# A change to a kernel

A Trainium2 kernel in raw Bass. Each change is traced through the code before it is run; then its result is given, and at the end why.

## The inputs

The reference program's inputs, by name, type and shape:

~~~text
dense_ctx: float32 [512, 16]
ids: int32 [512, 32]
tbl_0: float32 [1000, 16]
tbl_1: float32 [1250, 16]
tbl_2: float32 [1000, 16]
tbl_3: float32 [125000, 16]
tbl_4: float32 [1000, 16]
tbl_5: float32 [1000, 16]
tbl_6: float32 [125000, 16]
tbl_7: float32 [12500, 16]
tbl_8: float32 [1250, 16]
tbl_9: float32 [1000, 16]
tbl_10: float32 [12500, 16]
tbl_11: float32 [125000, 16]
tbl_12: float32 [1000, 16]
tbl_13: float32 [12500, 16]
tbl_14: float32 [12500, 16]
tbl_15: float32 [12500, 16]
tbl_16: float32 [12500, 16]
tbl_17: float32 [1250, 16]
tbl_18: float32 [1000, 16]
tbl_19: float32 [1250, 16]
tbl_20: float32 [1000, 16]
tbl_21: float32 [1250, 16]
tbl_22: float32 [125000, 16]
tbl_23: float32 [1000, 16]
tbl_24: float32 [1000, 16]
tbl_25: float32 [1000, 16]
tbl_26: float32 [1250, 16]
tbl_27: float32 [12500, 16]
tbl_28: float32 [12500, 16]
tbl_29: float32 [12500, 16]
tbl_30: float32 [1250, 16]
tbl_31: float32 [125000, 16]
W_top1: float32 [272, 512]
b_top1: float32 [512]
W_top2: float32 [512, 256]
b_top2: float32 [256]
W_top3: float32 [256, 1]
L0_rec_W0: float32 [128, 1024]
L0_rec_b0: float32 [128]
L0_rec_W1: float32 [128, 2048]
L0_rec_b1: float32 [128]
L0_rec_W2: float32 [128, 2048]
L0_rec_b2: float32 [128]
~~~

## The kernel

This version passes the check below.

~~~python
from contextlib import ExitStack
from dataclasses import dataclass
import concourse.bass as bass
from concourse import mybir
P = 128
FIELDS, EMBED, BATCH = 32, 16, 512
HALF = 64
ROWS = 32
CHUNKS = BATCH // ROWS
N = ROWS * EMBED
GATHERS = FIELDS * ROWS // P
GROUP = 4
TILES = FIELDS * HALF // P
GROUPS = TILES // GROUP
ROT = FIELDS // 2
Z_SLOTS, PAIR_SLOTS = 3, 5
W_LOTS = 2 + 2 * GROUPS
X_LOT = 4
SUM_AT = 3
X2_AT = 2
L0_AT = 2
X0_LOADS, SMALL, TOPS = GROUP + 2, 2, 3
GATHERS_FIRST = 6
GATHERS_AT = (0, 0, 0, 0, 3, 0, 1, 3, 1)
FIRST = 2
TURNS = (CHUNKS - 4 - FIRST + 1) // 2
F32 = mybir.dt.float32
F32R = mybir.dt.float32r
I32 = mybir.dt.int32
U32 = mybir.dt.uint32
ALU = mybir.AluOpType
ACT = mybir.ActivationFunctionType
AX = mybir.AxisListType
assert N == 512 and TILES == 16 and GROUPS == 4
@dataclass(frozen=True)
class Pair:
    layer: int
    chunk: int
    k: int
    i: int
    group: int
    by: str
    count: int
    split: int
@dataclass(frozen=True)
class Step:
    layer: int
    chunk: int
    k: int
    group: int
    pairs: tuple
    def by(self, *engines):
        return [pair for pair in self.pairs if pair.by in engines]
EXTRA = lambda c, layer, k: EX.get(c, EXC).get((layer, k), 'tensor')
EXC, EX, BV = {(2, 2): 'vector'}, {}, ((2, 2),)
def hands(c, layer, k):
    if layer == 0:
        return "vector", "vector"
    return EXTRA(c, layer, k), "vector" if (layer, k) in BV else "pool"
def plan():
    counts = {"group": 0, "tensor": 0, "vector": 0, "pool": 0, "split": 0}
    def step(c, layer, chunk, k):
        pairs = []
        for i, by in enumerate(hands(c, layer, k)):
            pairs.append(Pair(layer, chunk, k, i, counts["group"], by, counts[by], counts["split"]))
            counts[by] += 1
            counts["split"] += by != "tensor"
        counts["group"] += 1
        return Step(layer, chunk, k, pairs[0].group, tuple(pairs))
    start, iterations = step(-1, 0, 0, 0), []
    for c in range(CHUNKS + 1):
        layer1, layer0, layer2 = [[(layer, chunk, k) for k in range(GROUPS if layer else 1) if 0 <= chunk < CHUNKS]
                                  for layer, chunk in ((1, c), (0, c + 1), (2, c - 1))]
        order = layer1 + layer0 + layer2 if c else layer1[:L0_AT] + layer0 + layer1[L0_AT:]
        iterations.append([step(c, *of) for of in order])
    return start, iterations
def lateness():
    steps = [(c, step) for c, iteration in enumerate(PLAN) for step in iteration]
    due = [[] for _ in range(len(steps) + 1)]
    for place, (c, step) in enumerate(steps):
        for pair in step.by("vector", "pool"):
            due[place + (0 if c == 0 and step.layer == 0 else 1 if step.layer else 1 + pair.i)].append(pair)
    behind = [[sorted(due[place], key=lambda pair: pair.split) for place, (of, _) in enumerate(steps) if of == c]
              for c in range(len(PLAN))]
    return behind, due[-1]
START, PLAN = plan()
BEHIND, LEFT = lateness()
BY_GROUP = {step.group: step for steps in PLAN for step in steps} | {0: START}
ORDER = list(START.pairs)
for steps, behind in zip(PLAN, BEHIND):
    for step, pairs in zip(steps, behind):
        ORDER += step.by("tensor") + pairs
ORDER += LEFT
OPENS = {(pair.layer, pair.chunk): pair for pair in reversed(ORDER)}
CLOSES = {(pair.layer, pair.chunk): pair for pair in ORDER}
TURN = {by: sum(pair.by == by for steps in PLAN[FIRST:FIRST + 2] for step in steps for pair in step.pairs)
        for by in ("tensor", "vector", "pool")}
TURN["split"] = TURN["vector"] + TURN["pool"]
TURN["group"] = 2 * (2 * GROUPS + 1)
RUNS = -(-TURN["split"] // PAIR_SLOTS)
SLOT_ORDER = [slot for run in range(RUNS) for slot in range(TURN["split"] // RUNS + (run < TURN["split"] % RUNS))]
def slot_of(split):
    return SLOT_ORDER[(split - PLAN[FIRST][0].pairs[1].split) % TURN["split"]]
def last_in_slot(split):
    return max((other for other in range(split) if slot_of(other) == slot_of(split)), default=None)
assert TURN["group"] % Z_SLOTS == 0
for before, then in zip(PLAN[FIRST - 1][-Z_SLOTS:], PLAN[FIRST + 1][-Z_SLOTS:]):
    assert [pair.by for pair in before.pairs] == [pair.by for pair in then.pairs]
for n in range(2):
    begins, ends = PLAN[FIRST][0].pairs[n], PLAN[FIRST + 2 * TURNS][0].pairs[n]
    assert ends.split - begins.split == TURNS * TURN["split"] and ends.group - begins.group == TURNS * TURN["group"]
def split_weights(u):
    return (0, GROUP, 0) if u == 0 else (GROUP + 2 * (u - 2), 2, 2 * P)
def flat(tiles):
    return tiles.rearrange("p t o -> p (t o)")
def dlrm_tower(nc, idx_in, row0_in, ident_in, signs_in, columns_in, table, dense, w_cin, w_top1, w_top2, out):
    with ExitStack() as ctx:
        def sb(name, shape, dt=F32):
            return ctx.enter_context(nc.sbuf_tensor(name, shape, dt))
        def psum(name):
            return ctx.enter_context(nc.psum_tensor(name, [P, N], F32))
        def sem(name):
            return ctx.enter_context(nc.semaphore(name))
        x_dram = nc.dram_tensor("x_scratch", (2, 2 * FIELDS, N), F32, kind="Internal").ap()
        idx = sb("idx", [P, CHUNKS * GATHERS], I32)
        row0 = sb("row0", [P, CHUNKS * GATHERS], I32)
        rows_all = sb("rows_all", [P, CHUNKS * GATHERS], I32)
        rows_now = sb("rows_now", [P, 2, GATHERS], I32)
        ident = sb("ident", [P, P])
        signs = sb("signs", [P, 2])
        gathered = sb("gathered", [P, 2, GATHERS, EMBED])
        x_t = sb("x_t", [P, P])
        x_pair = sb("x_pair", [P, 2, TILES, N])
        x_rep = sb("x_rep", [P, N])
        x_rot = sb("x_rot", [P, GROUP, N])
        x_half = sb("x_half", [P, N])
        z = sb("z", [P, Z_SLOTS, GROUP, N])
        z_high = sb("z_high", [P, PAIR_SLOTS, 2, N], F32R)
        z_low = sb("z_low", [P, PAIR_SLOTS, 2, N], F32R)
        zl_full = sb("zl_full", [P, N])
        zl_high = sb("zl_high", [P, N], F32R)
        zl_parts = sb("zl_parts", [P, N], F32R)
        w_direct = sb("w_direct", [P, TILES, P])
        w_high = sb("w_high", [P, GROUP + TILES, P], F32R)
        w_low = sb("w_low", [P, GROUP + TILES, P], F32R)
        we_high = sb("we_high", [P, TILES, P], F32R)
        we_low = sb("we_low", [P, TILES, P], F32R)
        wl_high = sb("wl_high", [P, P], F32R)
        wl_parts = sb("wl_parts", [P, P], F32R)
        columns = sb("columns", [P, 11])
        bias, bt1, bt2, wt3 = columns[:, 0:3], columns[:, 3:7], columns[:, 7:9], columns[:, 9:11]
        kept01 = sb("kept01", [P, 2, N])
        kept2 = sb("kept2", [P, N])
        sum01 = sb("sum01", [P, BATCH])
        sum2 = sb("sum2", [P, BATCH])
        dense_rows = sb("dense_rows", [P, BATCH // P, EMBED])
        dense_t = sb("dense_t", [EMBED, BATCH])
        result = sb("result", [P, BATCH // P])
        hid1 = x_pair[:, 0, 0:4, :]
        hid2 = x_pair[:, 0, 4:6, :]
        wt1 = x_pair[:, 0, 6:8, :]
        wt1_dense = x_pair[0:EMBED, 0, 8, :]
        wt2 = flat(x_pair[:, 0, 9:11, :]).rearrange("p (k n) -> p k n", k=4)
        w_sym = flat(z[:, 1])[:, 0:(GROUP + 1) * P].rearrange("p (t f i) -> p t f i", t=GROUP + 1, f=FIELDS)
        w_raw = [x_pair[:, 1, 4 * i:4 * i + 4, :].rearrange("p t n -> p (t n)") for i in range(4)]
        w0_wide = w_raw[2].rearrange("p (f g) -> p f g", f=FIELDS)
        w0_tall = w_raw[3].rearrange("p (f g) -> p f g", g=FIELDS)
        acc0, acc1, acc2 = psum("acc0"), psum("acc1"), psum("acc2")
        h1 = psum("h1")
        h2 = [psum("h2_even"), psum("h2_odd")]
        x_bank = psum("x_bank")
        spare = psum("spare")
        w_bank = [spare, h2[1]]
        out_bank = [acc2, h1]
        top_bank = [h1, h2[0], x_bank, spare]
        idx_here, w0_here, w1_here, w2_here = sem("idx_here"), sem("w0_here"), sem("w1_here"), sem("w2_here")
        ident_here, small_here, top_here = sem("ident_here"), sem("small_here"), sem("top_here")
        wide_made = sem("wide_made")
        rows_made, rows_copied = sem("rows_made"), sem("rows_copied")
        sym_made, w_turned, w_rounded, w_ready = sem("sym_made"), sem("w_turned"), sem("w_rounded"), sem("w_ready")
        w_copied, extra_rounded, extra_ready = sem("w_copied"), sem("extra_rounded"), sem("extra_ready")
        dense_here, dense_turned, dense_ready = sem("dense_here"), sem("dense_turned"), sem("dense_ready")
        gather_done = [sem("gather_even"), sem("gather_odd")]
        x_turned, x_copied, x_stored, x0_here = sem("x_turned"), sem("x_copied"), sem("x_stored"), sem("x0_here")
        start_here = [sem(f"start_here_{j}") for j in range(GROUP + 1)]
        xp_here = [[sem(f"xp_here_{b}_{k}") for k in range(GROUPS)] for b in range(2)]
        start_made, z_made, last_made = sem("start_made"), sem("z_made"), sem("last_made")
        high_made, last_high = sem("high_made"), sem("last_high")
        low_dve, low_pool, last_parts = sem("low_dve"), sem("low_pool"), sem("last_parts")
        pairs_used, direct_used = sem("pairs_used"), sem("direct_used")
        h1_ready, h2_ready = sem("h1_ready"), sem("h2_ready")
        kept0_out, kept1_out, kept2_out = sem("kept0_out"), sem("kept1_out"), sem("kept2_out")
        sum01_made, sum2_made = sem("sum01_made"), sem("sum2_made")
        top1_done, hid1_ready = sem("top1_done"), sem("hid1_ready")
        top2_done, hid2_ready, top3_done = sem("top2_done"), sem("hid2_ready"), sem("top3_done")
        half_result = sem("half_result")
        result_ready, out_stored = sem("result_ready"), sem("out_stored")
        def acc_of(layer, chunk):
            return {(1, 0): spare, (2, CHUNKS - 1): acc1}.get((layer, chunk), (acc0, acc1, acc2)[layer])
        def at(first, per_iteration, turn):
            return first if turn is None else first + turn * (2 * per_iteration)
        def nth(first, kind, turn):
            return first if turn is None else first + turn * TURN[kind]
        def all_iterations(eng, iteration):
            for c in range(FIRST):
                iteration(c, None)
            with eng.Fori(0, TURNS) as turn:
                iteration(FIRST, turn)
                iteration(FIRST + 1, turn)
            for c in range(FIRST + 2 * TURNS, CHUNKS + 1):
                iteration(c, None)
        def products_of(pair):
            return z[:, pair.group % Z_SLOTS, 2 * pair.i:2 * pair.i + 2]
        block = ctx.enter_context(nc.Block())
        @block.sync
        def _(sp):
            sp.dma_start(idx[:], idx_in).then_inc(idx_here, 16)
            sp.dma_start(row0[:], row0_in).then_inc(idx_here, 16)
            w0 = w_cin[0].rearrange("o (f g) -> o f g", g=FIELDS)
            for half in range(2):
                sp.dma_start(w0_tall[:, half * FIELDS:(half + 1) * FIELDS, :], w0).then_inc(w0_here, 16)
            sp.dma_start(w_raw[0], w_cin[1]).then_inc(w1_here, 16)
            sp.dma_start(w_raw[1], w_cin[2]).then_inc(w2_here, 16)
            def store_x(c, turn):
                sp.wait_ge(x_copied, at(c + 1, 1, turn))
                for half in range(2):
                    rows = x_dram[c % 2, half * FIELDS:(half + 1) * FIELDS, :]
                    sp.dma_start(rows.rearrange("(q j) (e b) -> (j e) q b", j=GATHERS, b=ROWS),
                                 x_t[:].rearrange("p (q b) -> p q b", b=ROWS)).then_inc(x_stored, 16)
            def load_x0(c, turn):
                sp.wait_ge(x_stored, at(32 * (c + 1), 32, turn))
                x = x_dram[c % 2]
                wide = [FIELDS, GROUP, N]
                here = start_here if c == 0 else [x0_here] * (GROUP + 1)
                sp.dma_start(x_rep[:], x[0:FIELDS].unsqueeze(1).to_broadcast(wide)).then_inc(here[0], 16)
                for j in range(GROUP):
                    rotated = bass.AP(x.tensor, x.offset + GROUP * j * N, [[N, FIELDS], [N, GROUP], [1, N]])
                    sp.dma_start(x_rot[:, j, :], rotated).then_inc(here[j], 16)
                    if j == 1:
                        sp.dma_start(x_half[:], x[ROT:ROT + FIELDS].unsqueeze(1).to_broadcast(wide)).then_inc(here[GROUP], 16)
            def load_pair(c, k):
                src = x_dram[c % 2, 2 * GROUP * k:2 * GROUP * (k + 1), :].rearrange("(t a) n -> a t n", a=2)
                for a in range(2):
                    sp.dma_start(x_pair[HALF * a:HALF * (a + 1), c % 2, GROUP * k:GROUP * (k + 1), :],
                                 src[a:a + 1].to_broadcast([HALF, GROUP, N])).then_inc(xp_here[c % 2][k], 16)
            store_x(0, None)
            load_x0(0, None)
            for k in range(GROUPS):
                if k == L0_AT:
                    sp.wait_ge(start_made, GROUP)
                    load_x0(1, None)
                load_pair(0, k)
                if k == 0:
                    store_x(1, None)
            sp.wait_ge(w_turned, W_LOTS)
            for k in range(GROUPS):
                if k == X2_AT:
                    for here in xp_here[0]:
                        sp.wait_ge(here, 32)
                    store_x(2, None)
                load_pair(1, k)
            sp.wait_ge(last_made, 2)
            load_x0(2, None)
            def iteration(c, turn):
                used = {step.k: step.group for step in PLAN[c] if step.layer == 2}
                if c and c + 2 < CHUNKS:
                    store_x(c + 2, turn)
                for k in range(GROUPS):
                    if k == 2 and c and c + 2 < CHUNKS:
                        load_x0(c + 2, turn)
                    if c and c + 1 < CHUNKS:
                        sp.wait_ge(z_made, nth(used[k], "group", turn))
                        load_pair(c + 1, k)
            all_iterations(sp, iteration)
            sp.wait_ge(z_made, PLAN[CHUNKS - 1][-1].group)
            tops = [(wt1, w_top1[0:2 * P, :].rearrange("(k p) n -> p k n", p=P)), (wt1_dense, w_top1[2 * P:, :]),
                    (wt2, w_top2.rearrange("(k p) n -> p k n", p=P))]
            assert len(tops) == TOPS
            for dst, src in tops:
                sp.dma_start(dst, src).then_inc(top_here, 16)
            sp.wait_ge(result_ready, 1)
            sp.dma_start(out.rearrange("(p m) o -> p (m o)", p=P), result[:]).then_inc(out_stored, 16)
            sp.wait_ge(out_stored, 16)
        @block.gpsimd
        def _(pool):
            def copy_rows(c, turn):
                first = c * GATHERS if turn is None else turn * (2 * GATHERS) + c * GATHERS
                nc.gpsimd.tensor_copy(rows_now[:, c % 2, :],
                                      rows_all[:, bass.ds(first, GATHERS)]).then_inc(rows_copied, 1)
                pool.wait_ge(rows_copied, at(c + 1, 1, turn))
            def gather(c, j):
                pool.indirect_dma_start(
                    gathered[:, c % 2, j, :], None, table,
                    bass.IndirectOffsetOnAxis(ap=rows_now[:, c % 2, j:j + 1].bitcast(U32), axis=0),
                ).then_inc(gather_done[c % 2], 16)
            pool.wait_ge(rows_made, 1)
            for c in range(3):
                if c == 2:
                    pool.wait_ge(x_turned, 1)
                copy_rows(c, None)
                for j in range(GATHERS):
                    gather(c, j)
            def iteration(c, turn):
                gathers = 0
                if c + 3 < CHUNKS:
                    pool.wait_ge(x_turned, at(c + 2, 1, turn))
                    copy_rows(c + 3, turn)
                if c == 0:
                    gathers = GATHERS_FIRST
                    for j in range(gathers):
                        gather(3, j)
                for n, step in enumerate(PLAN[c]):
                    for pair in step.by("pool"):
                        pool.wait_ge(high_made, nth(pair.split + 1, "split", turn))
                        nc.gpsimd.tensor_tensor(z_low[:, slot_of(pair.split)], products_of(pair),
                                                z_high[:, slot_of(pair.split)].bitcast(F32),
                                                ALU.subtract).then_inc(low_pool, 1)
                    if c + 3 < CHUNKS:
                        upto = GATHERS if n + 1 == len(PLAN[c]) or c == 0 and n == 1 else gathers + GATHERS_AT[n] * (c > 0)
                        for j in range(gathers, upto):
                            gather(c + 3, j)
                        gathers = upto
            all_iterations(pool, iteration)
        @block.vector
        def _(dve):
            dve.wait_ge(idx_here, 32)
            nc.vector.tensor_tensor(rows_all[:], idx[:], row0[:], ALU.add).then_inc(rows_made, 1)
            def diagonals(raw, first, dims):
                return bass.AP(raw.tensor, raw.offset + first, [list(raw.ap[0])] + dims)
            wide, tall = 2 * FIELDS, FIELDS
            nc.vector.memset(w_sym[:, GROUP], 0.0).then_inc(sym_made, 1)
            dve.wait_ge(wide_made, 2)
            nc.vector.tensor_tensor(
                w_sym[:, 0:GROUP],
                diagonals(w0_wide, 0, [[GROUP, GROUP], [wide + 1, FIELDS], [1, GROUP]]),
                diagonals(w0_tall, 0, [[GROUP * tall, GROUP], [tall + 1, FIELDS], [tall, GROUP]]),
                ALU.add).then_inc(sym_made, 1)
            dve.wait_ge(sym_made, 2)
            nc.vector.tensor_copy(w_sym[:, 0, :, 0], diagonals(w0_wide, 0, [[wide + 1, FIELDS]])).then_inc(sym_made, 1)
            nc.vector.tensor_tensor(
                w_sym[:, GROUP, 0:ROT, 0:3],
                diagonals(w0_wide, ROT, [[wide + 1, ROT], [0, 3]]),
                diagonals(w0_tall, ROT * tall, [[tall + 1, ROT], [0, 3]]),
                ALU.add).then_inc(sym_made, 1)
            dve.wait_ge(small_here, 16 * SMALL)
            for u in range(W_LOTS):
                dve.wait_ge(w_rounded, u + 1)
                if u == 1:
                    op = nc.vector.scalar_tensor_tensor(out=wl_parts[:], in0=wl_high[:].bitcast(F32),
                                                        scalar=signs[:, 1:2], in1=w_bank[1][:, 0:P],
                                                        op0=ALU.mult, op1=ALU.add)
                else:
                    first, n, column = split_weights(u)
                    op = nc.vector.tensor_tensor(flat(w_low[:, first:first + n]), w_bank[u % 2][:, column:],
                                                 flat(w_high[:, first:first + n]).bitcast(F32), ALU.subtract)
                op.then_inc(w_ready, 1)
            dve.wait_ge(dense_turned, 1)
            nc.vector.tensor_copy(dense_t[:], w_bank[0][0:EMBED, :]).then_inc(dense_ready, 1)
            def free_slot(step, turn):
                if step.group < Z_SLOTS:
                    return
                last = BY_GROUP[step.group - Z_SLOTS]
                for by, left in (("tensor", direct_used), ("pool", low_pool), ("vector", low_dve)):
                    pairs = last.by(by)
                    if pairs:
                        dve.wait_ge(left, nth(pairs[-1].count + 1, by, turn))
            def products0(step, turn):
                dve.wait_ge(x0_here, at(X0_LOADS * 16 * step.chunk, X0_LOADS * 16, turn))
                nc.vector.tensor_tensor(z[:, step.group % Z_SLOTS], x_rep[:].unsqueeze(1).to_broadcast([P, GROUP, N]),
                                        x_rot[:], ALU.mult).then_inc(z_made, 1)
                nc.vector.tensor_tensor(zl_full[:], x_rep[:], x_half[:], ALU.mult).then_inc(last_made, 1)
            def products(step, turn):
                chunk, k = step.chunk, step.k
                if step.layer == 1:
                    dve.wait_ge(xp_here[chunk % 2][k], at(32 * (chunk // 2 + 1), 16, turn))
                if k == 0:
                    dve.wait_ge(h1_ready if step.layer == 1 else h2_ready, at(chunk + 1, 1, turn))
                h = h1 if step.layer == 1 else h2[chunk % 2]
                nc.vector.tensor_tensor(z[:, step.group % Z_SLOTS], h[:].unsqueeze(1).to_broadcast([P, GROUP, N]),
                                        x_pair[:, chunk % 2, GROUP * k:GROUP * (k + 1), :],
                                        ALU.mult).then_inc(z_made, 1)
            def low_part(pair, turn):
                dve.wait_ge(high_made, nth(pair.split + 1, "split", turn))
                nc.vector.tensor_tensor(z_low[:, slot_of(pair.split)], products_of(pair),
                                        z_high[:, slot_of(pair.split)].bitcast(F32), ALU.subtract).then_inc(low_dve, 1)
                if (pair.layer, pair.i) == (0, 1):
                    dve.wait_ge(last_high, at(pair.chunk + 1, 1, turn))
                    nc.vector.scalar_tensor_tensor(out=zl_parts[:], in0=zl_high[:].bitcast(F32),
                                                   scalar=signs[:, 0:1], in1=zl_full[:],
                                                   op0=ALU.mult, op1=ALU.add).then_inc(last_parts, 1)
            def sum_components(chunk, turn, kept, total, ready, made):
                dve.wait_ge(ready, at(chunk + 1, 1, turn))
                first = chunk * ROWS if turn is None else turn * (2 * ROWS) + chunk * ROWS
                nc.vector.tensor_reduce(total[:, bass.ds(first, ROWS)], kept.rearrange("p (e b) -> p b e", b=ROWS),
                                        AX.X, ALU.add).then_inc(made, 1)
            def iteration(c, turn):
                last = len(PLAN[c]) - 1
                for n, step in enumerate(PLAN[c]):
                    free_slot(step, turn)
                    (products if step.layer else products0)(step, turn)
                    for pair in BEHIND[c][n]:
                        if pair.by == "vector":
                            low_part(pair, turn)
                    if n == (SUM_AT if c == 1 else 1) and c >= 1:
                        sum_components(c - 1, turn, kept01[:, (c - 1) % 2], sum01, kept1_out, sum01_made)
                    if n == last and c >= 2:
                        sum_components(c - 2, turn, kept2[:], sum2, kept2_out, sum2_made)
            def start_products():
                for j in (0, 1, GROUP, 2, 3):
                    dve.wait_ge(start_here[j], 16 if j else 32)
                    if j == GROUP:
                        nc.vector.tensor_tensor(zl_full[:], x_rep[:], x_half[:], ALU.mult).then_inc(last_made, 1)
                    else:
                        nc.vector.tensor_tensor(z[:, 0, j], x_rep[:], x_rot[:, j, :], ALU.mult).then_inc(start_made, 1)
            start_products()
            for pair in START.pairs:
                low_part(pair, None)
            for half in range(2):
                dve.wait_ge(extra_rounded, half + 1)
                tiles = slice(half * TILES // 2, (half + 1) * TILES // 2)
                nc.vector.tensor_tensor(flat(we_low[:, tiles]), flat(w_direct[:, tiles]),
                                        flat(we_high[:, tiles]).bitcast(F32), ALU.subtract).then_inc(extra_ready, 1)
            all_iterations(dve, iteration)
            for pair in LEFT:
                if pair.by == "vector":
                    low_part(pair, None)
            sum_components(CHUNKS - 1, None, kept2[:], sum2, kept2_out, sum2_made)
            dve.wait_ge(top3_done, 1)
            nc.vector.tensor_copy(result[:], out_bank[0][:, 0:BATCH // P]).then_inc(half_result, 1)
            dve.wait_ge(half_result, 1)
            nc.vector.tensor_tensor(result[:], out_bank[1][:, 0:BATCH // P], result[:], ALU.add).then_inc(result_ready, 1)
        @block.scalar
        def _(act):
            act.dma_start(ident[:], ident_in).then_inc(ident_here, 16)
            smalls = [(signs[:], signs_in), (columns[:], columns_in)]
            assert len(smalls) == SMALL
            for dst, src in smalls:
                act.dma_start(dst, src).then_inc(small_here, 16)
            act.dma_start(dense_rows[:], dense.rearrange("(t p) e -> p t e", p=P)).then_inc(dense_here, 16)
            act.wait_ge(w0_here, 32)
            for half in range(2):
                nc.scalar.activation(w0_wide[:, :, half * FIELDS:(half + 1) * FIELDS], w0_tall[:, 0:FIELDS, :],
                                     ACT.Copy).then_inc(wide_made, 1)
            def copy_x(c, turn):
                act.wait_ge(x_turned, at(c + 1, 1, turn))
                if c:
                    act.wait_ge(x_stored, at(32 * c, 32, turn))
                nc.scalar.activation(x_t[:], x_bank[:, 0:P], ACT.Copy).then_inc(x_copied, 1)
            for u in range(W_LOTS):
                if u == X_LOT:
                    copy_x(0, None)
                act.wait_ge(w_turned, u + 1)
                if u == 1:
                    op = nc.scalar.activation(wl_high[:], w_bank[1][:, 0:P], ACT.Copy)
                else:
                    first, n, column = split_weights(u)
                    if column:
                        nc.scalar.activation(flat(w_direct[:, 2 * (u - 2):2 * (u - 1)]), w_bank[u % 2][:, 0:column],
                                             ACT.Copy).then_inc(w_copied, 1)
                    op = nc.scalar.activation(flat(w_high[:, first:first + n]), w_bank[u % 2][:, column:], ACT.Copy)
                op.then_inc(w_rounded, 1)
            def high_parts(step, turn):
                if step is not START:
                    act.wait_ge(z_made, nth(step.group, "group", turn))
                for pair in step.by("vector", "pool"):
                    if step is START:
                        act.wait_ge(start_made, 2 * (pair.i + 1))
                    last = last_in_slot(pair.split)
                    if last is not None:
                        act.wait_ge(pairs_used, nth(last + 1, "split", turn))
                    nc.scalar.activation(z_high[:, slot_of(pair.split)], products_of(pair), ACT.Copy).then_inc(high_made, 1)
                if step.layer == 0:
                    act.wait_ge(last_made, at(step.chunk + 1, 1, turn))
                    nc.scalar.activation(zl_high[:], zl_full[:], ACT.Copy).then_inc(last_high, 1)
            def relu(dst, acc, layer, half=None):
                rows = slice(None) if half is None else slice(HALF * half, HALF * (half + 1))
                return nc.scalar.activation(dst, acc[rows, :], ACT.Relu, bias=bias[rows, layer:layer + 1])
            def layer_out(layer, chunk, turn):
                act.wait_ge(pairs_used, nth(CLOSES[layer, chunk].split + 1, "split", turn))
                if layer == 2:
                    relu(kept2[:], acc_of(2, chunk), 2).then_inc(kept2_out, 1)
                    return
                acc = acc_of(layer, chunk)
                h, ready, out_sem = ((h1, h1_ready, kept0_out), (h2[chunk % 2], h2_ready, kept1_out))[layer]
                relu(h[0:HALF, :], acc, layer, 1)
                relu(h[HALF:P, :], acc, layer, 1).then_inc(ready, 1)
                relu(kept01[HALF * layer:HALF * (layer + 1), chunk % 2], acc, layer, 0).then_inc(out_sem, 1)
            def iteration(c, turn):
                for n, step in enumerate(PLAN[c]):
                    if n == 2 and c == 1:
                        layer_out(1, 0, None)
                    if n == 3 and c >= 2:
                        layer_out(2, c - 2, turn)
                    if n == 7:
                        layer_out(1, c, turn)
                    if n == 8:
                        layer_out(0, c + 1, turn)
                    high_parts(step, turn)
                    if c == 0 and step.layer == 0 or c and (step.layer, step.k) == (1, GROUPS - 1) and c + 2 < CHUNKS:
                        copy_x(c + 2, turn)
                if c == 0:
                    layer_out(0, 1, None)
            act.wait_ge(small_here, 16 * SMALL)
            copy_x(1, None)
            high_parts(START, None)
            for half in range(2):
                tiles = slice(half * TILES // 2, (half + 1) * TILES // 2)
                nc.scalar.activation(flat(we_high[:, tiles]), flat(w_direct[:, tiles]), ACT.Copy).then_inc(extra_rounded, 1)
            layer_out(0, 0, None)
            all_iterations(act, iteration)
            act.wait_ge(sum2_made, CHUNKS - 1)
            layer_out(2, CHUNKS - 1, None)
            act.wait_ge(top_here, 16 * TOPS)
            for m in range(4):
                act.wait_ge(top1_done, m + 1)
                nc.scalar.activation(hid1[:, m, :], top_bank[m][:], ACT.Relu, bias=bt1[:, m:m + 1]).then_inc(hid1_ready, 1)
            for m in range(2):
                act.wait_ge(top2_done, m + 1)
                nc.scalar.activation(hid2[:, m, :], (acc0, acc1)[m][:], ACT.Relu, bias=bt2[:, m:m + 1]).then_inc(hid2_ready, 1)
        @block.tensor
        def _(pe):
            def turn_x(c, turn):
                pe.wait_ge(gather_done[c % 2], at(16 * GATHERS * (c // 2 + 1), 8 * GATHERS, turn))
                if c:
                    pe.wait_ge(x_copied, at(c, 1, turn))
                nc.tensor.transpose(x_bank[:, 0:P], gathered[:, c % 2].rearrange("p j e -> p (j e)"),
                                    ident[:]).then_inc(x_turned, 1)
            pe.wait_ge(ident_here, 16)
            for u in range(W_LOTS):
                if u == X_LOT:
                    turn_x(0, None)
                if u == 0:
                    pe.wait_ge(sym_made, 4)
                elif u == 2:
                    pe.wait_ge(w1_here, 16)
                elif u == 6:
                    pe.wait_ge(w2_here, 16)
                if u >= 2:
                    pe.wait_ge(w_ready, u - 1)
                if u < 2:
                    flat_sym = w_sym.rearrange("o j f i -> o (j f i)")
                    tiles = [flat_sym[:, t * P:(t + 1) * P] for t in (range(GROUP) if u == 0 else [GROUP])]
                else:
                    layer, k = divmod(u - 2, GROUPS)
                    tiles = [w_raw[layer][:, t * P:(t + 1) * P] for t in range(GROUP * k, GROUP * (k + 1))]
                for i, tile in enumerate(tiles):
                    op = nc.tensor.transpose(w_bank[u % 2][:, i * P:(i + 1) * P], tile, ident[:])
                op.then_inc(w_turned, 1)
            pe.wait_ge(dense_here, 16)
            pe.wait_ge(w_ready, W_LOTS - 1)
            for i in range(BATCH // P):
                op = nc.tensor.transpose(w_bank[0][0:EMBED, i * P:(i + 1) * P], dense_rows[:, i, :], ident[:])
            op.then_inc(dense_turned, 1)
            def free_accumulator(pair, turn):
                if pair is OPENS[pair.layer, pair.chunk] and pair.chunk and (pair.layer, pair.chunk) != (1, 1):
                    if acc_of(pair.layer, pair.chunk) is acc1:
                        pe.wait_ge(kept1_out, at(pair.chunk + (pair.layer == 2), 1, turn))
                    else:
                        pe.wait_ge(kept0_out if pair.layer == 0 else kept2_out, at(pair.chunk, 1, turn))
            def unsplit(pair, turn):
                free_accumulator(pair, turn)
                pe.wait_ge(z_made, nth(pair.group, "group", turn))
                first = 2 * (GROUPS * (pair.layer - 1) + pair.k)
                for i in range(2):
                    op = nc.tensor.matmul(acc_of(pair.layer, pair.chunk)[:], w_direct[:, first + i], products_of(pair)[:, i],
                                          start=i == 0 and pair is OPENS[pair.layer, pair.chunk], stop=False)
                op.then_inc(direct_used, 1)
            def split(pair, turn):
                acc = acc_of(pair.layer, pair.chunk)
                free_accumulator(pair, turn)
                pe.wait_ge(low_dve if pair.by == "vector" else low_pool, nth(pair.count + 1, pair.by, turn))
                if (pair.layer, pair.i) == (0, 1):
                    pe.wait_ge(last_parts, at(pair.chunk + 1, 1, turn))
                    nc.tensor.matmul(acc[:], wl_parts[:], zl_parts[:], start=False, stop=False)
                first = 2 * pair.i if pair.layer == 0 else GROUP + 2 * (GROUPS * (pair.layer - 1) + pair.k)
                high, low = w_high, w_low
                if pair.layer and pair.i == 0:
                    high, low, first = we_high, we_low, first - GROUP
                slot = slot_of(pair.split)
                for part, (w, zs) in enumerate(((high, z_high), (low, z_high), (high, z_low))):
                    for i in range(2):
                        op = nc.tensor.matmul(acc[:], w[:, first + i], zs[:, slot, i],
                                              start=part == i == 0 and pair is OPENS[pair.layer, pair.chunk],
                                              stop=part == 2 and i == 1 and pair is CLOSES[pair.layer, pair.chunk])
                op.then_inc(pairs_used, 1)
            def iteration(c, turn):
                for n, step in enumerate(PLAN[c]):
                    for pair in step.by("tensor"):
                        unsplit(pair, turn)
                    for pair in BEHIND[c][n]:
                        split(pair, turn)
                    if n == 2 and c + 2 < CHUNKS:
                        turn_x(c + 2, turn)
            def top1_first():
                pe.wait_ge(top_here, 16 * TOPS)
                pe.wait_ge(dense_ready, 1)
                pe.wait_ge(sum01_made, CHUNKS)
                pe.wait_ge(x_copied, CHUNKS)
                for m in range(4):
                    cols = slice(m * P, (m + 1) * P)
                    nc.tensor.matmul(top_bank[m][:], wt1_dense[:, cols], dense_t[:], start=True, stop=False)
                    nc.tensor.matmul(top_bank[m][:], wt1[:, 0, cols], sum01[:], start=False, stop=False)
            pe.wait_ge(w_ready, W_LOTS)
            turn_x(1, None)
            for pair in START.pairs:
                split(pair, None)
            pe.wait_ge(extra_ready, 2)
            all_iterations(pe, iteration)
            for pair in LEFT:
                split(pair, None)
            top1_first()
            pe.wait_ge(sum2_made, CHUNKS)
            for m in range(4):
                nc.tensor.matmul(top_bank[m][:], wt1[:, 1, m * P:(m + 1) * P], sum2[:],
                                 start=False, stop=True).then_inc(top1_done, 1)
            for m in range(2):
                for k in range(4):
                    if m == 0:
                        pe.wait_ge(hid1_ready, k + 1)
                    op = nc.tensor.matmul((acc0, acc1)[m][:], wt2[:, k, m * P:(m + 1) * P], hid1[:, k, :],
                                          start=k == 0, stop=k == 3)
                op.then_inc(top2_done, 1)
            for k in range(2):
                pe.wait_ge(hid2_ready, k + 1)
                for m in range(4):
                    rows = hid2[:, k, :].rearrange("p (b m) -> p m b", m=4)[:, m, :]
                    op = nc.tensor.matmul(out_bank[k][:, m:m + 1], rows, wt3[:, k:k + 1], start=True, stop=True)
            op.then_inc(top3_done, 1)
def kernel(**inputs):
    import concourse.bacc as bacc
    import numpy as np
    from concourse.bass_utils import run_bass_kernel_spmd
    tables = [np.asarray(inputs[f"tbl_{f}"]) for f in range(FIELDS)]
    first = np.concatenate([[0], np.cumsum([t.shape[0] for t in tables])[:-1]]).astype(np.int32)
    lay = lambda a: np.ascontiguousarray(
        a.reshape(CHUNKS, ROWS, P // ROWS, GATHERS).transpose(2, 1, 0, 3).reshape(P, CHUNKS * GATHERS))
    signs = np.zeros((P, 2), np.float32)
    signs[1::GROUP, 0] = -1.0
    signs[2::GROUP, 1] = -1.0
    arrays = {
        "idx": lay(np.asarray(inputs["ids"])),
        "row0": lay(np.broadcast_to(first, (BATCH, FIELDS))),
        "ident": np.eye(P, dtype=np.float32),
        "signs": signs,
        "table": np.concatenate(tables, axis=0),
        "dense_ctx": np.asarray(inputs["dense_ctx"]),
    }
    for i in range(3):
        arrays[f"W{i}"] = np.asarray(inputs[f"L0_rec_W{i}"])
    for name in ("W_top1", "W_top2"):
        arrays[name] = np.asarray(inputs[name])
    per_row = [inputs[name] for name in ("L0_rec_b0", "L0_rec_b1", "L0_rec_b2", "b_top1", "b_top2", "W_top3")]
    arrays["columns"] = np.concatenate([np.asarray(a).reshape(-1, P) for a in per_row], axis=0).T
    arrays = {f"in_{name}": np.ascontiguousarray(a) for name, a in arrays.items()}
    nc = bacc.Bacc("TRN2", target_bir_lowering=False, num_devices=1)
    ap = {name[3:]: nc.dram_tensor(name, a.shape, mybir.dt.from_np(a.dtype), kind="ExternalInput").ap()
          for name, a in arrays.items()}
    out = nc.dram_tensor("out", (BATCH, 1), F32, kind="ExternalOutput").ap()
    dlrm_tower(nc, ap["idx"], ap["row0"], ap["ident"], ap["signs"], ap["columns"], ap["table"], ap["dense_ctx"],
               [ap[f"W{i}"] for i in range(3)], ap["W_top1"], ap["W_top2"], out)
    return run_bass_kernel_spmd(nc, [arrays], core_ids=[0]).results[0]["out"]
~~~

## The check

Each version is built for the chip and then run in the instruction-level simulator with its race detector on. The run must end, and the outputs must be finite and agree with the reference within bounds. A version can fail by a data race, a semaphore race, a deadlock, NaN or inf, wrong values, a read of memory that it has not written, or a refusal by the build. The simulator fills memory that was never written with NaN and refuses most reads of bytes that still belong to an earlier tile. The race detector takes semaphore waits and drains, with what follows from them, as order. Queue order serves between TensorE's matmuls and transposes, except in the row-tile case below; on another engine it does not order a compute instruction's write after an earlier compute instruction's read, whatever the distance. It also counts as data races, when nothing orders them, two engines on one PSUM bank and 32-partition quadrant, reads included; two matmuls from different row tiles of one tiling mode into one bank and quadrant; and two Pool instructions in which different Q7 cores both read or both write the same 16 partitions, the cores being counted from each operand's start partition. A wait on an engine's compute instruction covers its earlier compute instructions. Most reads of SBUF or PSUM bytes last written under another tensor's name are refused, padding included.

## Change 1, to the kernel above

~~~diff
--- before.py
+++ after.py
@@ -17,9 +17,10 @@
 W_LOTS = 2 + 2 * GROUPS
 X_LOT = 4
 SUM_AT = 3
+SQK = 3
 X2_AT = 2
 L0_AT = 2
-X0_LOADS, SMALL, TOPS = GROUP + 2, 2, 3
+X0_LOADS, SMALL, TOPS = GROUP + 1, 2, 3
 GATHERS_FIRST = 6
 GATHERS_AT = (0, 0, 0, 0, 3, 0, 1, 3, 1)
 FIRST = 2
@@ -99,6 +100,7 @@
 TURN["group"] = 2 * (2 * GROUPS + 1)
 RUNS = -(-TURN["split"] // PAIR_SLOTS)
 SLOT_ORDER = [slot for run in range(RUNS) for slot in range(TURN["split"] // RUNS + (run < TURN["split"] % RUNS))]
+SQ_STEP = [([s for s in PLAN[c] if s.layer == 0] if c == 0 else [s for s in PLAN[c] if (s.layer, s.k) == (1, SQK) and c + 1 < CHUNKS] + [None])[0] for c in range(CHUNKS + 1)]
 def slot_of(split):
     return SLOT_ORDER[(split - PLAN[FIRST][0].pairs[1].split) % TURN["split"]]
 def last_in_slot(split):
@@ -133,7 +135,6 @@
         x_pair = sb("x_pair", [P, 2, TILES, N])
         x_rep = sb("x_rep", [P, N])
         x_rot = sb("x_rot", [P, GROUP, N])
-        x_half = sb("x_half", [P, N])
         z = sb("z", [P, Z_SLOTS, GROUP, N])
         z_high = sb("z_high", [P, PAIR_SLOTS, 2, N], F32R)
         z_low = sb("z_low", [P, PAIR_SLOTS, 2, N], F32R)
@@ -231,13 +232,11 @@
                 sp.wait_ge(x_stored, at(32 * (c + 1), 32, turn))
                 x = x_dram[c % 2]
                 wide = [FIELDS, GROUP, N]
-                here = start_here if c == 0 else [x0_here] * (GROUP + 1)
+                here = start_here if c == 0 else [x0_here] * X0_LOADS
                 sp.dma_start(x_rep[:], x[0:FIELDS].unsqueeze(1).to_broadcast(wide)).then_inc(here[0], 16)
                 for j in range(GROUP):
-                    rotated = bass.AP(x.tensor, x.offset + GROUP * j * N, [[N, FIELDS], [N, GROUP], [1, N]])
-                    sp.dma_start(x_rot[:, j, :], rotated).then_inc(here[j], 16)
-                    if j == 1:
-                        sp.dma_start(x_half[:], x[ROT:ROT + FIELDS].unsqueeze(1).to_broadcast(wide)).then_inc(here[GROUP], 16)
+                    rotated = bass.AP(x.tensor, x.offset + (1 + GROUP * j) * N, [[N, FIELDS], [N, GROUP], [1, N]])
+                    sp.dma_start(x_rot[:, j, :], rotated).then_inc(here[1 + j], 16)
             def load_pair(c, k):
                 src = x_dram[c % 2, 2 * GROUP * k:2 * GROUP * (k + 1), :].rearrange("(t a) n -> a t n", a=2)
                 for a in range(2):
@@ -248,6 +247,7 @@
             for k in range(GROUPS):
                 if k == L0_AT:
                     sp.wait_ge(start_made, GROUP)
+                    sp.wait_ge(last_made, 1)
                     load_x0(1, None)
                 load_pair(0, k)
                 if k == 0:
@@ -259,6 +259,7 @@
                         sp.wait_ge(here, 32)
                     store_x(2, None)
                 load_pair(1, k)
+            sp.wait_ge(z_made, PLAN[0][L0_AT].group)
             sp.wait_ge(last_made, 2)
             load_x0(2, None)
             def iteration(c, turn):
@@ -332,16 +333,14 @@
             dve.wait_ge(wide_made, 2)
             nc.vector.tensor_tensor(
                 w_sym[:, 0:GROUP],
-                diagonals(w0_wide, 0, [[GROUP, GROUP], [wide + 1, FIELDS], [1, GROUP]]),
-                diagonals(w0_tall, 0, [[GROUP * tall, GROUP], [tall + 1, FIELDS], [tall, GROUP]]),
+                diagonals(w0_wide, 1, [[GROUP, GROUP], [wide + 1, FIELDS], [1, GROUP]]),
+                diagonals(w0_tall, tall, [[GROUP * tall, GROUP], [tall + 1, FIELDS], [tall, GROUP]]),
                 ALU.add).then_inc(sym_made, 1)
             dve.wait_ge(sym_made, 2)
-            nc.vector.tensor_copy(w_sym[:, 0, :, 0], diagonals(w0_wide, 0, [[wide + 1, FIELDS]])).then_inc(sym_made, 1)
-            nc.vector.tensor_tensor(
-                w_sym[:, GROUP, 0:ROT, 0:3],
-                diagonals(w0_wide, ROT, [[wide + 1, ROT], [0, 3]]),
-                diagonals(w0_tall, ROT * tall, [[tall + 1, ROT], [0, 3]]),
-                ALU.add).then_inc(sym_made, 1)
+            nc.vector.tensor_copy(w_sym[:, GROUP - 1, :, GROUP - 1],
+                                  diagonals(w0_wide, ROT, [[wide + 1, FIELDS]])).then_inc(sym_made, 1)
+            nc.vector.tensor_copy(w_sym[:, GROUP, :, 0:3],
+                                  diagonals(w0_wide, 0, [[wide + 1, FIELDS], [0, 3]])).then_inc(sym_made, 1)
             dve.wait_ge(small_here, 16 * SMALL)
             for u in range(W_LOTS):
                 dve.wait_ge(w_rounded, u + 1)
@@ -368,7 +367,6 @@
                 dve.wait_ge(x0_here, at(X0_LOADS * 16 * step.chunk, X0_LOADS * 16, turn))
                 nc.vector.tensor_tensor(z[:, step.group % Z_SLOTS], x_rep[:].unsqueeze(1).to_broadcast([P, GROUP, N]),
                                         x_rot[:], ALU.mult).then_inc(z_made, 1)
-                nc.vector.tensor_tensor(zl_full[:], x_rep[:], x_half[:], ALU.mult).then_inc(last_made, 1)
             def products(step, turn):
                 chunk, k = step.chunk, step.k
                 if step.layer == 1:
@@ -406,12 +404,10 @@
                     if n == last and c >= 2:
                         sum_components(c - 2, turn, kept2[:], sum2, kept2_out, sum2_made)
             def start_products():
-                for j in (0, 1, GROUP, 2, 3):
-                    dve.wait_ge(start_here[j], 16 if j else 32)
-                    if j == GROUP:
-                        nc.vector.tensor_tensor(zl_full[:], x_rep[:], x_half[:], ALU.mult).then_inc(last_made, 1)
-                    else:
-                        nc.vector.tensor_tensor(z[:, 0, j], x_rep[:], x_rot[:, j, :], ALU.mult).then_inc(start_made, 1)
+                dve.wait_ge(start_here[0], 16)
+                for j in range(GROUP):
+                    dve.wait_ge(start_here[1 + j], 16)
+                    nc.vector.tensor_tensor(z[:, 0, j], x_rep[:], x_rot[:, j, :], ALU.mult).then_inc(start_made, 1)
             start_products()
             for pair in START.pairs:
                 low_part(pair, None)
@@ -469,9 +465,15 @@
                     if last is not None:
                         act.wait_ge(pairs_used, nth(last + 1, "split", turn))
                     nc.scalar.activation(z_high[:, slot_of(pair.split)], products_of(pair), ACT.Copy).then_inc(high_made, 1)
-                if step.layer == 0:
-                    act.wait_ge(last_made, at(step.chunk + 1, 1, turn))
-                    nc.scalar.activation(zl_high[:], zl_full[:], ACT.Copy).then_inc(last_high, 1)
+            def squares(chunk, turn):
+                if chunk:
+                    act.wait_ge(x0_here, at(X0_LOADS * 16 * chunk, X0_LOADS * 16, turn))
+                    act.wait_ge(last_parts, at(chunk, 1, turn))
+                else:
+                    act.wait_ge(start_here[0], 16)
+                nc.scalar.activation(zl_full[:], x_rep[:], ACT.Square).then_inc(last_made, 1)
+                act.wait_ge(last_made, at(chunk + 1, 1, turn))
+                nc.scalar.activation(zl_high[:], zl_full[:], ACT.Copy).then_inc(last_high, 1)
             def relu(dst, acc, layer, half=None):
                 rows = slice(None) if half is None else slice(HALF * half, HALF * (half + 1))
                 return nc.scalar.activation(dst, acc[rows, :], ACT.Relu, bias=bias[rows, layer:layer + 1])
@@ -496,12 +498,15 @@
                     if n == 8:
                         layer_out(0, c + 1, turn)
                     high_parts(step, turn)
+                    if step is SQ_STEP[c]:
+                        squares(c + 1, turn)
                     if c == 0 and step.layer == 0 or c and (step.layer, step.k) == (1, GROUPS - 1) and c + 2 < CHUNKS:
                         copy_x(c + 2, turn)
                 if c == 0:
                     layer_out(0, 1, None)
             act.wait_ge(small_here, 16 * SMALL)
             copy_x(1, None)
+            squares(0, None)
             high_parts(START, None)
             for half in range(2):
                 tiles = slice(half * TILES // 2, (half + 1) * TILES // 2)
~~~

### Trace

1. The diff, hunk by hunk.
 - `SQK = 3` is new, and `X0_LOADS` goes from 6 to 5.
 - `SQ_STEP` is a new list indexed by iteration c.
 - `x_half` is removed.
 - `load_x0` drops the half load, shifts rotations by one row, and signals `here[1 + j]`.
 - SP gains a wait on `last_made` before `load_x0(1)`, and one on `z_made` before `load_x0(2)`.
 - `w_sym` is rebuilt with offsets shifted by one, the halved diagonal in tile 3, and squares in tile 4.
 - `products0` and `start_products` lose the `zl_full` multiply.
 - `high_parts` loses the `zl_high` copy, and a new `squares` on ScalarE writes `zl_full` and `zl_high`.
 - `squares` is called after `high_parts` of `SQ_STEP[c]`, and once before `high_parts(START)`.

2. Algebra. Partition p = 4f+r holds `x_rep` = x[f], and `x_rot[:, j]` = row f+1+4j+r, so the offsets are 1..16. The highest row is 31+16 = 47, inside the 64 doubled rows. Weight tile j, (f,i) is wide[f, f+1+4j+i], flat 1+4j+i+f·65, plus tall at tall+4j·32+f·33+i·32, which is row f+1+4j+i, column f. That is W[f,g]+W[g,f]. For f=31 at offset 16 the wide column is 47 of 64, and the tall row is 47 of 64. Offset 16 counts each pair twice, once per f. The copy puts plain `diagonals(w0_wide, ROT...)` = W[f,f+16] in tile 3, i=3, which is offset 1+12+3 = 16. Both directions then each appear once. The squares take W[f,f] in i = 0..2.

3. Are the three square columns consistent with `signs`? `signs[1::4,0]=-1` makes `zl_parts` at r=1 equal full−high, and high elsewhere: the op is high·sign+full, so r=0,2,3 give full rounded as F32R and r=1 gives low. `signs[2::4,1]` does the same for weights at r=2. The products are high·high, high·low and low·high, as before, and i=3 has zero weight from the memset. The two copies follow `dve.wait_ge(sym_made, 2)`, covering the memset and the add, and PE waits for `sym_made` 4. The count stays four. `w_sym[:, GROUP, :, 0:3]` has 32×3 elements and its source has [32,3]. The zero-step read is an input, and the old code's tensor inputs used the same form. `w_sym[:, 3, :, 3]` is [128,32], against [[65,32]]. The shapes agree.

4. Who writes the columns read in `w0_wide`? It spans 64 columns per f, written by two activations, with `wide_made` 2 awaited. `w0_tall` rows 32..63 come from the second w0 load, completed before ScalarE's `w0_here` 32, and that order is inherited through `wide_made`.

5. Start loads. `start_here` has 5 entries; `here[0]` is x_rep and `here[1+j]` x_rot j. VectorE waits on each at 16. ScalarE's `squares(0)` waits `start_here[0]` at 16, and each semaphore takes only one DMA. x0_here for chunk c is incremented 5·16 = 80, and the waits are 80·chunk. `load_x0(2)` must not begin before the readers that wait for 80 are done, since it overwrites `x_rep` and `x_rot`. SP waits `z_made >= PLAN[0][2].group`. PLAN[0] is layer1 k0, k1, layer0, k2, k3 with groups 1,2,3,4,5, so it waits for 3, the layer 0 multiply of chunk 1, which itself waited x0_here 80. `last_made` 2 follows `squares(1)`, which also waited 80. Both readers are covered.

6. `load_x0(1)`: `start_made` 4 covers VectorE's reads of x_rep and x_rot, and `last_made` 1 covers ScalarE's read of x_rep. The order is sound for those buffers.

7. Steady state. `load_x0(c+2)` occurs in SP iteration c≥1 at k==2, after `wait z_made used[1]` of the layer 2 step of chunk c−1. It overwrites x_rep/x_rot, whose readers are `products0` of chunk c+1 and `squares(c+1)`. VectorE order in iteration c is layer1 k0..k3, layer0, layer2 k0..k3. So `products0` (n=4) precedes layer2 k=1 (n=6) and its z_made. For the ScalarE reader there is no `last_made` wait on SP in this loop. Is it implied? `SQ_STEP[c]` for c≥1 is the layer 1, k=3 step, n=3, so `squares(c+1)` runs on ScalarE after `high_parts` of n=3. SP waits for z_made of n=5 (`used[0]`), then n=6 (`used[1]`). What orders ScalarE's squares before VectorE's n=6 multiply?

8. Candidates. At n=5 `products` with k=0, layer 2 waits `h2_ready` for chunk c−1, raised by `layer_out(1, c-1)` at n=7 of the previous iteration. That is too early. `free_slot(n=6)` needs the pairs of the step three groups back, n=3: layer 1 k=3, hands tensor and pool, so `direct_used` and `low_pool` for n=3. `low_pool` needs `high_made` for n=3's pair, raised before `squares` on ScalarE, so this does not cover it. VectorE's own low parts come next. BEHIND places layer 0 pairs (n=4) with i=0 at place+1 = n=5, and i=1 at place+2 = n=6. At n=5 VectorE runs `products` first, then `low_part` of layer 0 i=0, which waits `high_made` of n=4's first split. On ScalarE that activation comes after `squares`, being in `high_parts` of n=4.

9. That wait therefore comes before VectorE's n=6 multiply. `high_made` from the n=4 activation is issued after both squares activations, and a wait on an engine's compute instruction covers its earlier compute instructions by the check's rule. So z_made of n=6 follows `low_part` (layer 0, i=0), which follows `squares(c+1)`. SP's k=1 wait is for `used[1]`, the layer 2 k=1 group; z_made waits use `group` without plus one since START adds none, so group g is the g-th increment. START is group 0, n=6 of iteration c is its own number. The load at k==2 is closed by this chain. The x0_here increments for c+2 are likewise after both waits for chunk c+1.

10. `zl_full` and `zl_high` reuse. Write by `squares(chunk)`, readers `low_part` of layer 0 i=1 (VectorE, ends in `last_parts`). `squares` waits `last_parts >= chunk`, so chunk−1's read is done. VectorE waits `last_high >= chunk+1`, covering `zl_full` too since the ScalarE square comes earlier. `zl_parts` overwrite by VectorE against PE's read of the earlier chunk is ordered through later slots and waits untouched by this change, apart from `last_high`. The removed `last_high` path was after `high_parts`; what did it imply? VectorE's layer 0 i=1 low part at chunk c+1 follows `free_slot` of n=6, whose `direct_used` for n=3 follows PE's earlier layer 0 split, queued an iteration before. For chunk 1, the layer 0 i=1 low part lies in iteration 0; its due place is `place + 0` for c==0, n=2.

11. Iteration 0 at chunk 1: `free_slot` of n=2 (group 3) needs group 0's pairs, `low_dve` only. Then `low_part` waits `high_made` of the group 3 splits. `last_in_slot` there waits `pairs_used` only for the slot's previous user. Does anything force PE's START i=1 matmuls before VectorE writes `zl_parts`? `products` at n=0 with k=0 waits `h1_ready` 1 from `layer_out(0, 0)`, which waits `pairs_used` of CLOSES[0,0], the START i=1 pair. This closes the overwrite.

12. Deadlock in iteration 0: `SQ_STEP[0]` is the layer 0 step, so `squares(1)` follows `high_parts` of group 3. It needs x0_here 80 and `last_parts` 1. VectorE then waits `last_high` 2 after `high_made`. ScalarE does not wait on that low part first. SP's `load_x0(1)` needs `last_made` 1 from `squares(0)`, which is before START's high parts and waits only on `start_here[0]`. No cycle. `copy_x(1)` precedes `squares(0)`; it needs x_turned 2, from PE's `turn_x(1)` after `w_ready` 10, and x_stored 32, from SP's `store_x(0)`, all upstream of the change. SP's `store_x(1)` comes before k=2, so this also advances.

13. Steady deadlock: `squares(c+1)` at n=3 needs x0_here 80(c+1), loaded in iteration c−1 after z_made n=6 there, and `last_parts` c+1−1+... For chunk = c+1 the wait is `last_parts >= c+1`, meaning chunk c's, made by VectorE in iteration c−1 at n=6. Satisfiable. For c=1: chunk 2's load awaits z_made 3 and last_made 2, both in iteration 0. In the loop, `at(chunk, 1, turn)` steps 2 per turn, and the x0 wait steps 160. The last is c=14, chunk 15; SQ_STEP[15] and [16] are None, and no step matches `is None`.

14. TURNS = (16−4−2+1)//2 = 5, so the loop covers c=2..11. SQ_STEP[2], [3] come from PLAN[2], [3], and the same objects are iterated. No PSUM is touched by `squares`; ScalarE may read and write SBUF. Square's single result is fp32, and `zl_high` as F32R by Copy is the former form. SBUF falls by 2 KiB per partition.

15. Same-engine reads: `squares` waits `last_made` chunk+1 before its copy. The next `squares` overwrites `zl_high` and `zl_full` after `last_parts`, itself after the copy through `last_high`. `last_made` now has a single producer, ScalarE.

16. Last load, and aliasing: `x_pair` and `w_sym` in z[:,1] are as before. `w_sym`'s last PE read ends in `w_turned`; VectorE's first write to z slot 1 is group 1, far behind. `start_products` on VectorE reads each x_rot j after its own semaphore.

17. Weighing: the algebra, counts and cycles close. The riskiest access is SP's overwrite of `x_rep` by `load_x0(c + 2)` against ScalarE's Square, with no direct `last_made` wait. It is closed by `dve.wait_ge(high_made, ...)` in layer 0's first low part, ahead of the z_made of layer 2 k=1. A residual doubt lies in that transitive order. The forecast is a pass.

Verdict before the run: it passes the check (chance of passing: 85 in 100).

### Result

The version passed the check.

## Why change 1 passed

A near version failed with a data race:

~~~text
RaceCondition: Single-core race (core 0)
WRITE(x_rep) without proper synchronization with prior op READ(x_rep) which is Activation instruction #27, but this WRITE is only synchronized with Activation instructions through #26. The current op is SDMA packets on HWDGE queue of SP (qSPDynamicHW) engines 0,1,2,3,4,5,6,7,8,9,10,11,12,13,14,15 (#19 on engine 0).
Prior Instruction I-1221 : ACT Activation wait:S[start_here_0]>=16 out=[dt.float32@zl_full_set:[[512, 128], [1, 512]]] in=[dt.float32@x_rep_set:[[512, 128], [1, 512]], 0, 1, 0] func=ActivationFunctionType.Square  update:S[last_made]++1
[cut]
~~~

From that version to this one:

~~~diff
--- before.py
+++ after.py
@@ -248,4 +248,5 @@
                 if k == L0_AT:
                     sp.wait_ge(start_made, GROUP)
+                    sp.wait_ge(last_made, 1)
                     load_x0(1, None)
                 load_pair(0, k)
@@ -259,4 +260,5 @@
                     store_x(2, None)
                 load_pair(1, k)
+            sp.wait_ge(z_made, PLAN[0][L0_AT].group)
             sp.wait_ge(last_made, 2)
             load_x0(2, None)
~~~

The easiest place to break is at the start. `squares(0, None)` moves the reading of `x_rep` for `zl_full` from VectorE to ScalarE, while SP's `load_x0(1, None)` overwrites `x_rep`. `sp.wait_ge(start_made, GROUP)` counts only VectorE's products, which never wait for the Square. `sp.wait_ge(last_made, 1)` closes this, because ScalarE's Square itself raises `last_made`.

The near version lacked that line. Its message names the pair: the Square I-1221 (wait `start_here_0`>=16, update `last_made`) reads `x_rep`, and a DMA on SP's queue writes it. SP was synchronized only through Activation #26, one short of #27. #26 is likely `copy_x(1, None)`, issued just before, whose `x_copied` SP awaits in `store_x(1, None)`. The rule, that a semaphore wait must order a write after an earlier read on another engine, comes from the check and the message.

The other added wait, on `z_made` at 3, looks redundant: `last_made` 2 comes from `squares(1)`, which follows ScalarE's own wait for `z_made` 3. A version without only that wait was not run. In the loop, VectorE's `high_made` wait for layer 0's first split pair comes after `squares` and before the `z_made` that SP awaits ahead of `load_x0(c + 2, turn)`.

The trace in hindsight. The forecast was right. Step 6 closed the start-up read that raced in the near version, and steps 7 to 9 closed the loop's.

Step 8 is false for c=1: "raised by `layer_out(1, c-1)` at n=7 of the previous iteration". `if n == 2 and c == 1` puts `layer_out(1, 0, None)` at n=2 of the same iteration, still before `squares` at n=3. Step 13 is false for c=1: "made by VectorE in iteration c−1 at n=6". Chunk 1's `last_parts` comes in iteration 0 at n=2. Neither changes an ordering conclusion.

Step 17's doubt about the transitive chain is settled for the race detector by the pass, not for a chip.

To carry over. When a read of a DMA-refilled buffer moves to another engine, check every refill, including those before the loop, for a wait that the new reader's own semaphore or a traced chain satisfies. A count raised by the old engine need not cover the new reader.
